# Semaphore waits between the GpSimd constant fills of a pipelined cross-attention and FFN kernel

A Trainium2 kernel in raw Bass, reviewed for correctness before it was run.

## The reference

~~~python
import numpy as np
import jax
import jax.numpy as jnp
def _softmax(x, axis=-1):
    return jax.nn.softmax(x, axis=axis)
def _gelu(x):
    return jax.nn.gelu(x, approximate=True)
def _silu(x):
    return jax.nn.silu(x)
def _sigmoid(x):
    return jax.nn.sigmoid(x)
def _layernorm(x, axis=-1, eps=1e-05):
    m = jnp.mean(x, axis=axis, keepdims=True)
    v = jnp.var(x, axis=axis, keepdims=True)
    return (x - m) / jnp.sqrt(v + eps)
def _scatter_add(tgt, idx, src, axis=0):
    return tgt.at[idx].add(src)
def _segment_sum(src, seg, n):
    return jax.ops.segment_sum(src, seg, n)
kernel_name = 'mk_xattn_ffn_d1_seqx_r2_882e9a'
def setup_inputs(seed: int=0):
    np.random.seed(seed)
    _w = jnp.asarray
    def _rec_inputs():
        import jax
        import jax.numpy as jnp
        _rk = jax.random.key(seed)
        x = -0.0002928 + 1 * jax.random.normal(jax.random.fold_in(_rk, 1), (4, 2048, 512), jnp.float32)
        _lenS = 2048 - jax.random.randint(jax.random.fold_in(_rk, 7), (4,), 0, max(1, 2048 // 4) + 1, jnp.int32)
        _lenS2 = 128 - jax.random.randint(jax.random.fold_in(_rk, 8), (4,), 0, max(1, 128 // 4) + 1, jnp.int32)
        _ctx_768P = jax.random.normal(jax.random.fold_in(_rk, 11), (4, 16, 384), jnp.float32)
        _ctx_768c = jax.random.dirichlet(jax.random.fold_in(_rk, 511), 0.3 * jnp.ones((16,), jnp.float32), (4, 128))
        _ctx_768t = jnp.einsum('bsk,bkd->bsd', _ctx_768c, _ctx_768P)
        _ctx_768t = _ctx_768t * jax.lax.rsqrt(jnp.mean(jnp.square(_ctx_768t)) + 1e-12) * 0.953939
        ctx_768 = 2.09791e-05 + 1.00001 * (_ctx_768t + 0.3 * jax.random.normal(jax.random.fold_in(_rk, 611), (4, 128, 384), jnp.float32))
        return (x, ctx_768)
    x, ctx_768 = _rec_inputs()
    def _L0_xattn_setup():
        import jax, jax.numpy as jnp
        import numpy as np
        N_HEADS = 16
        DIMS = 512
        D_CTX = 384
        HEAD = DIMS // N_HEADS
        key = jax.random.key(seed)
        ks = jax.random.split(key, 10)
        s_q = 1.0 / np.sqrt(DIMS)
        s_c = 1.0 / np.sqrt(D_CTX)
        return {'x': jax.random.normal(ks[0], (2, 1024, DIMS), jnp.float32), 'context': jax.random.normal(ks[1], (2, 1024, D_CTX), jnp.float32), 'w_q': jax.random.normal(ks[2], (DIMS, DIMS), jnp.float32) * s_q, 'b_q': jax.random.normal(ks[3], (DIMS,), jnp.float32) * 0.01, 'w_k': jax.random.normal(ks[4], (D_CTX, DIMS), jnp.float32) * s_c, 'b_k': jax.random.normal(ks[5], (DIMS,), jnp.float32) * 0.01, 'w_v': jax.random.normal(ks[6], (D_CTX, DIMS), jnp.float32) * s_c, 'b_v': jax.random.normal(ks[7], (DIMS,), jnp.float32) * 0.01, 'w_o': jax.random.normal(ks[8], (DIMS, DIMS), jnp.float32) * s_q, 'b_o': jax.random.normal(ks[9], (DIMS,), jnp.float32) * 0.01}
    _L0_xattn_all = _L0_xattn_setup()
    _L0_xattn_in = {k: v for k, v in _L0_xattn_all.items() if k in ('w_q', 'b_q', 'w_k', 'b_k', 'w_v', 'b_v', 'w_o', 'b_o')}
    del _L0_xattn_all
    def _L0_ffn_setup():
        import jax, jax.numpy as jnp
        import numpy as np
        INPUT_SIZE = 512
        OUTPUT_SIZE = 512
        key = jax.random.key(seed)
        kx, kt, kp, ktn, kpn = jax.random.split(key, 5)
        x = jax.random.normal(kx, (8, 1024, INPUT_SIZE), dtype=jnp.float32)
        theta = jax.random.normal(kt, (INPUT_SIZE, OUTPUT_SIZE), dtype=jnp.float32) * 0.02
        phi = jax.random.normal(kp, (INPUT_SIZE, OUTPUT_SIZE), dtype=jnp.float32) * 0.02
        theta_noise = jax.random.normal(ktn, (INPUT_SIZE, OUTPUT_SIZE), dtype=jnp.float32) * 0.01
        phi_noise = jax.random.normal(kpn, (INPUT_SIZE, OUTPUT_SIZE), dtype=jnp.float32) * 0.01
        return {'x': x, 'theta': theta, 'phi': phi, 'theta_noise': theta_noise, 'phi_noise': phi_noise}
    _L0_ffn_all = _L0_ffn_setup()
    _L0_ffn_in = {k: v for k, v in _L0_ffn_all.items() if k in ('theta', 'phi', 'theta_noise', 'phi_noise')}
    del _L0_ffn_all
    return {'x': x, 'ctx_768': ctx_768, 'L0_xattn_w_q': _L0_xattn_in['w_q'], 'L0_xattn_b_q': _L0_xattn_in['b_q'], 'L0_xattn_w_k': _L0_xattn_in['w_k'], 'L0_xattn_b_k': _L0_xattn_in['b_k'], 'L0_xattn_w_v': _L0_xattn_in['w_v'], 'L0_xattn_b_v': _L0_xattn_in['b_v'], 'L0_xattn_w_o': _L0_xattn_in['w_o'], 'L0_xattn_b_o': _L0_xattn_in['b_o'], 'L0_ffn_theta': _L0_ffn_in['theta'], 'L0_ffn_phi': _L0_ffn_in['phi'], 'L0_ffn_theta_noise': _L0_ffn_in['theta_noise'], 'L0_ffn_phi_noise': _L0_ffn_in['phi_noise']}
def reference(x, ctx_768, L0_xattn_w_q, L0_xattn_b_q, L0_xattn_w_k, L0_xattn_b_k, L0_xattn_w_v, L0_xattn_b_v, L0_xattn_w_o, L0_xattn_b_o, L0_ffn_theta, L0_ffn_phi, L0_ffn_theta_noise, L0_ffn_phi_noise):
    import jax
    import jax.numpy as jnp
    def _L0_xattn_ref(x, context, w_q, b_q, w_k, b_k, w_v, b_v, w_o, b_o):
        import jax, jax.numpy as jnp
        import numpy as np
        N_HEADS = 16
        DIMS = 512
        D_CTX = 384
        HEAD = DIMS // N_HEADS
        B, Lq, D = x.shape
        q = x @ w_q + b_q
        k = context @ w_k + b_k
        v = context @ w_v + b_v
        q = q.reshape(B, Lq, N_HEADS, HEAD)
        k = k.reshape(B, -1, N_HEADS, HEAD)
        v = v.reshape(B, -1, N_HEADS, HEAD)
        scale = 1.0 / np.sqrt(HEAD).astype(np.float32)
        scores = jnp.einsum('bqhd,bkhd->bhqk', q, k) * scale
        weights = jax.nn.softmax(scores, axis=-1)
        out = jnp.einsum('bhqk,bkhd->bqhd', weights, v).reshape(B, Lq, D)
        return out @ w_o + b_o
    def _L0_ffn_ref(x, theta, phi, theta_noise, phi_noise):
        import jax, jax.numpy as jnp
        import numpy as np
        INPUT_SIZE = 512
        OUTPUT_SIZE = 512
        real = jnp.einsum('bti,io->bto', x, jnp.cos(theta + theta_noise))
        imag = jnp.einsum('bti,io->bto', x, jnp.sin(phi + phi_noise))
        return jnp.sqrt(real * real + imag * imag)
    x = x + _L0_xattn_ref(_layernorm(x, axis=-1), ctx_768, L0_xattn_w_q, L0_xattn_b_q, L0_xattn_w_k, L0_xattn_b_k, L0_xattn_w_v, L0_xattn_b_v, L0_xattn_w_o, L0_xattn_b_o)
    x = x + _L0_ffn_ref(_layernorm(x, axis=-1), L0_ffn_theta, L0_ffn_phi, L0_ffn_theta_noise, L0_ffn_phi_noise)
    return x
_drawn_inputs = setup_inputs
def setup_inputs(seed=0):
    import zlib
    import numpy as np
    out = dict(_drawn_inputs(seed))
    spreads = {}
    factors = {'L0_xattn_b_q': 36.444,
     'L0_xattn_b_k': 64.0,
     'L0_xattn_b_v': 6.792,
     'L0_xattn_b_o': 6.531,
     'L0_ffn_theta': 8.0,
     'L0_ffn_theta_noise': 8.0}
    for name, (base, spread) in spreads.items():
        noise = np.random.default_rng([zlib.crc32(name.encode()), seed]).standard_normal(out[name].shape)
        drawn = base * np.exp(spread * noise) if base else spread * noise
        out[name] = jnp.asarray(drawn.astype(out[name].dtype))
    for name, factor in factors.items():
        out[name] = (out[name] * factor).astype(out[name].dtype)
    return out
~~~

## The kernel before

This version failed with a data race:

~~~text
RaceCondition: Serialization hazard (Pool instruction with Q7 core 6 writing SBUF partitions 96-111 then Pool instruction with Q7 core 0 writing SBUF partitions 96-111): the earlier instruction is Pool instruction #9 and engine Pool is only synchronized with Pool instructions through #5 when the current instruction issues; two Q7 cores both reading, or both writing, the same 16 SBUF partitions at the same time can corrupt data and hang the Pool engine (seen on trn2 hardware). Make the Pool engine wait for the earlier instruction's completion before it issues the current one.
Earlier instruction:
I-348 :  PL Memset out=[dt.float32@minus_half_set:[[4, 128], [1, 4]]] mode=Const constant=3204448256  update:S[consts_made]++1
Current instruction:
I-349 :  PL Memset out=[dt.float32@kstack_set+786432:[[8192, 1], [1, 8192]]] mode=Const constant=1065353216  update:S[consts_made]++1
~~~

~~~python
from contextlib import ExitStack
import concourse.bass as bass
from concourse import mybir
ALU = mybir.AluOpType
ACT = mybir.ActivationFunctionType
AX = mybir.AxisListType
F32 = mybir.dt.float32
F32R = mybir.dt.float32r
P = 128
NB = 4
LQ = 2048
LK = 128
D = 512
DC = 384
NH = 16
HD = D // NH
T = 256
SUB = T // P
NT = NB * LQ // T
FT = D // P
CT = DC // P
HG = P // HD
NG = NH // HG
PAIRS = NH // 2
SCALE = float(HD) ** -0.5
LN_EPS = 1e-5
KROWS = 3 * HD + 1
MAXROW = 3 * HD
PI = 3.14159265358979
TWO_PI_HI = 6.28125
TWO_PI_MID = 0.0019350051879882812
TWO_PI_LO = 2 * PI - TWO_PI_HI - TWO_PI_MID
ROUND = 1.5 * 2.0 ** 23
SIN_MAX = 3.1415925
CONSTS = 5
ANGLE_STEPS = 8
FIRST = -2
LOOP_FIRST = 1
LOOP_TURNS = 7
LAST = NT
class Tile:
    def __init__(self, turn, c):
        self.turn, self.c = turn, c
        self.static = isinstance(turn, int)
    def __add__(self, n):
        return Tile(self.turn, self.c + n)
    @property
    def exists(self):
        return not self.static or 0 <= self.c < NT
    @property
    def batch(self):
        return self.c % NB
    @property
    def chunk(self):
        return self.turn + self.c // NB
    def count(self, per, n):
        return self.turn * (NB * per) + (self.c * per + n)
def wait(eng, sem, tile, per, n):
    if tile.static and tile.c * per + n <= 0:
        return
    eng.wait_ge(sem, tile.count(per, n))
def steps(eng, step):
    for c in range(FIRST, LOOP_FIRST):
        step(Tile(0, c))
    with eng.Fori(0, LOOP_TURNS) as turn:
        for c in range(LOOP_FIRST, LOOP_FIRST + NB):
            step(Tile(turn, c))
    for c in range(LOOP_FIRST + NB * LOOP_TURNS, LAST + 1):
        step(Tile(0, c))
def xattn_ffn(nc, x, ctx_768, w_q, b_q, w_k, b_k, w_v, b_v, w_o, b_o, theta, phi, theta_noise, phi_noise, out):
    with ExitStack() as stack:
        def sb(name, shape, dt=F32):
            return stack.enter_context(nc.sbuf_tensor(name, shape, dt))
        def ps(name, shape):
            return stack.enter_context(nc.psum_tensor(name, shape, F32))
        def sem(name):
            return stack.enter_context(nc.semaphore(name))
        ident = sb("ident", [P, P])
        ones = sb("ones", [P, HD])
        wq = sb("wq", [P, 2, FT, D], F32R)
        wo = sb("wo", [P, 2, FT, D], F32R)
        wcos = sb("wcos", [P, 2, FT, D], F32R)
        wsin = sb("wsin", [P, 2, FT, D], F32R)
        kstack = sb("kstack", [P, HG, NG, NB, LK], F32R)
        v_sb = sb("v_sb", [P, NB, D])
        bq_col = sb("bq_col", [P, FT])
        bk_col = sb("bk_col", [P, FT])
        bo_row = sb("bo_row", [P, D])
        minus_half = sb("minus_half", [P, 2 * SUB])
        kmask = sb("kmask", [P, NG, HG, LK], F32R)
        xres = sb("xres", [P, NB, SUB, D])
        xn = sb("xn", [P, 2, SUB, D])
        xt1 = sb("xt1", [P, 2, FT, T], F32R)
        xt2 = sb("xt2", [P, 2, FT, T], F32R)
        qt = sb("qt", [P, 2, NG, T], F32R)
        qstack = sb("qstack", [P, HG, NG, T], F32R)
        probs = sb("probs", [P, 4, 2, T])
        rden = sb("rden", [P, T])
        att = sb("att", [P, T])
        att_t = sb("att_t", [P, 2, FT, T], F32R)
        sq_real = sb("sq_real", [P, SUB, D])
        sq_imag = sb("sq_imag", [P, D])
        stats = sb("stats", [P, 2 * SUB, 6])
        meanvar = sb("meanvar", [P, 2 * SUB, 2])
        vareps = sb("vareps", [P, 2 * SUB])
        rstd = sb("rstd", [P, 2 * SUB])
        rowmax = sb("rowmax", [P, SUB, NH])
        negmax = sb("negmax", [NH, T], F32R)
        ctx_in = probs[:].rearrange("p a b n -> p (a b n)")[:, 0:NB * DC].rearrange("p (b c) -> p b c", b=NB)
        ctx_t = xn[:].rearrange("p a s d -> p (a s) d")[:, 0:CT, :]
        bv_row = sq_imag
        raw = [xres[:, 2 * i:2 * i + 2].rearrange("p b s d -> p (b s) d") for i in range(2)]
        raw += [probs[:].rearrange("p a b n -> p (a b n)").rearrange("p (f d) -> p f d", f=FT),
                xn[:].rearrange("p a s d -> p (a s) d")]
        kt_hi = xt1[:].rearrange("p a f t -> p (a f t)").rearrange("p (g b k) -> p g b k", g=NG, b=NB)
        kt_lo = xt2[:].rearrange("p a f t -> p (a f t)").rearrange("p (g b k) -> p g b k", g=NG, b=NB)
        gen = ps("gen", [P, 4, 512])
        scores = ps("scores", [P, 2, 2, T])
        num = ps("num", [P, 2, T])
        den = ps("den", [P, 2, T])
        consts_made = sem("consts_made")
        passed = sem("passed")
        ident_zero = sem("ident_zero")
        ctx_loaded = sem("ctx_loaded")
        wk_loaded = sem("wk_loaded")
        wv_loaded = sem("wv_loaded")
        bias_loaded = sem("bias_loaded")
        raw_loaded = [sem(f"raw{i}_loaded") for i in range(4)]
        ctxt_mm = sem("ctxt_mm")
        ctxt_ready = sem("ctxt_ready")
        kt_mm = sem("kt_mm")
        kthi_ready = sem("kthi_ready")
        ktlo_ready = sem("ktlo_ready")
        v_mm = sem("v_mm")
        v_ready = sem("v_ready")
        kstack_loaded = sem("kstack_loaded")
        whi_ready = sem("whi_ready")
        wlo_ready = sem("wlo_ready")
        angle_step = sem("angle_step")
        trig_ready = sem("trig_ready")
        x_loaded = [sem(f"x_loaded{b}") for b in range(NB)]
        out_stored = [sem(f"out_stored{b}") for b in range(NB)]
        bn_done = sem("bn_done")
        bn2_done = sem("bn2_done")
        stats_ready = sem("stats_ready")
        vareps_ready = sem("vareps_ready")
        rstd_ready = sem("rstd_ready")
        xn1_ready = sem("xn1_ready")
        xn2_ready = sem("xn2_ready")
        xb_ready = sem("xb_ready")
        tr1_mm = sem("tr1_mm")
        xt1_hi = sem("xt1_hi")
        xt1_ready = sem("xt1_ready")
        q_mm = sem("q_mm")
        q_hi = sem("q_hi")
        q_ready = sem("q_ready")
        qstack_loaded = sem("qstack_loaded")
        kmask_ready = sem("kmask_ready")
        smax_mm = sem("smax_mm")
        max_ready = sem("max_ready")
        maxt_mm = sem("maxt_mm")
        negmax_ready = sem("negmax_ready")
        negmax_loaded = sem("negmax_loaded")
        st_mm = sem("st_mm")
        exp_done = sem("exp_done")
        pv_mm = sem("pv_mm")
        rden_ready = sem("rden_ready")
        att_done = sem("att_done")
        att_hi = sem("att_hi")
        att_ready = sem("att_ready")
        wo_mm = sem("wo_mm")
        x2_ready = sem("x2_ready")
        tr2_mm = sem("tr2_mm")
        xt2_hi = sem("xt2_hi")
        xt2_ready = sem("xt2_ready")
        ffn_mm = sem("ffn_mm")
        sq_done = sem("sq_done")
        sum_ready = sem("sum_ready")
        root_ready = sem("root_ready")
        result_ready = sem("result_ready")
        x_tiles = x.rearrange("b (i p s) f -> b i p s f", p=P, s=SUB)
        out_tiles = out.rearrange("b (i p s) f -> b i p s f", p=P, s=SUB)
        def rows(w):
            return w.rearrange("(f p) n -> p f n", p=P)
        block = stack.enter_context(nc.Block())
        @block.sync
        def _(sp):
            sp.dma_start(ctx_in, ctx_768.rearrange("b p c -> p b c")).then_inc(ctx_loaded, 16)
            sp.dma_start(raw[0][:, 0:CT, :], rows(w_k)).then_inc(wk_loaded, 16)
            sp.dma_start(raw[1][:, 0:CT, :], rows(w_v)).then_inc(wv_loaded, 16)
            sp.dma_start(bq_col[:], b_q.rearrange("(f p) -> p f", p=P), allow_slow_non_contiguous=True).then_inc(bias_loaded, 16)
            sp.dma_start(bk_col[:], b_k.rearrange("(f p) -> p f", p=P), allow_slow_non_contiguous=True).then_inc(bias_loaded, 16)
            sp.dma_start(bv_row[:], b_v.partition_broadcast(P)).then_inc(bias_loaded, 16)
            sp.dma_start(bo_row[:], b_o.partition_broadcast(P)).then_inc(bias_loaded, 16)
            sp.wait_ge(ctxt_mm, CT)
            sp.dma_start(raw[2], rows(w_q)).then_inc(raw_loaded[2], 16)
            sp.wait_ge(kt_mm, NG)
            sp.dma_start(raw[0], rows(theta)).then_inc(raw_loaded[0], 16)
            sp.wait_ge(v_mm, NB)
            sp.dma_start(raw[1], rows(theta_noise)).then_inc(raw_loaded[1], 16)
            sp.dma_start(raw[3], rows(w_o)).then_inc(raw_loaded[3], 16)
            sp.wait_ge(kthi_ready, NG)
            sp.wait_ge(ktlo_ready, NG)
            for j in range(HG):
                for i, part in enumerate((kt_hi, kt_hi, kt_lo)):
                    sp.dma_start(kstack[HD * i:HD * (i + 1), j].bitcast(F32),
                                 part[HD * j:HD * (j + 1)].bitcast(F32)).then_inc(kstack_loaded, 16)
            sp.wait_ge(wlo_ready, 2)
            sp.dma_start(raw[2], rows(phi)).then_inc(raw_loaded[2], 16)
            sp.dma_start(raw[3], rows(phi_noise)).then_inc(raw_loaded[3], 16)
            sp.wait_ge(wlo_ready, 3)
            sp.dma_start(xres[:, 0], x_tiles[0, 0]).then_inc(x_loaded[0], 16)
            def step(s):
                new, done, load = s + 1, s + -1, s + 3
                if new.exists:
                    wait(sp, q_ready, new, 2, 2)
                    sp.sem_inc(passed, 1)
                    wait(sp, st_mm, s, PAIRS, PAIRS)
                    for j in range(HG):
                        for i, part in enumerate((0, 1, 0)):
                            sp.dma_start(qstack[HD * i:HD * (i + 1), j].bitcast(F32),
                                         qt[HD * j:HD * (j + 1), part].bitcast(F32)).then_inc(qstack_loaded, 16)
                    wait(sp, negmax_ready, new, 1, 1)
                    sp.dma_start(qstack[MAXROW:MAXROW + 1].rearrange("p j g t -> p (j g) t").bitcast(F32),
                                 negmax[:].bitcast(F32)).then_inc(negmax_loaded, 16)
                if done.exists:
                    wait(sp, result_ready, done, SUB, SUB)
                    sp.sem_inc(passed, 1)
                    sp.dma_start(out_tiles[done.batch, done.chunk], xres[:, done.batch]).then_inc(out_stored[done.batch], 16)
                if load.exists:
                    if done.exists:
                        sp.wait_ge(out_stored[done.batch], 16 * (done.chunk + 1))
                        sp.sem_inc(passed, 1)
                    sp.dma_start(xres[:, load.batch], x_tiles[load.batch, load.chunk]).then_inc(x_loaded[load.batch], 16)
            steps(sp, step)
            for b in range(NB):
                sp.wait_ge(out_stored[b], 16 * NT // NB)
        @block.gpsimd
        def _(pool):
            pool.memset(ident[:], 0.0).then_inc(ident_zero, 1)
            pool.wait_ge(ident_zero, 1)
            pool.affine_select(out=ident[:], in_=ident[:], compare_op=ALU.not_equal, fill=1.0, base=0,
                               pattern=[[-1, P]], channel_multiplier=1).then_inc(consts_made, 1)
            pool.memset(ones[:], 1.0).then_inc(consts_made, 1)
            pool.memset(minus_half[:], -0.5).then_inc(consts_made, 1)
            pool.memset(kstack[MAXROW:MAXROW + 1].bitcast(F32), 1.0).then_inc(consts_made, 1)
            pool.memset(kmask[:].bitcast(F32), 0.0).then_inc(consts_made, 1)
            pool.wait_ge(consts_made, CONSTS)
            pool.wait_ge(bias_loaded, 64)
            def step(s):
                new, done = s + 2, s + -1
                lo, hi = 0 if new.exists else SUB, 2 * SUB if s.exists else SUB
                if new.exists or s.exists:
                    wait(pool, stats_ready, new, 1, 1)
                    wait(pool, xn1_ready, new, 1, 0)
                    wait(pool, xn2_ready, done, 1, 1)
                    pool.sem_inc(passed, 1)
                    pool.tensor_scalar(vareps[:, lo:hi], meanvar[:, lo:hi, 1], LN_EPS, None, ALU.add).then_inc(vareps_ready, 1)
                    wait(pool, vareps_ready, new, 1, 1)
                    pool.tensor_tensor(rstd[:, lo:hi], vareps[:, lo:hi], minus_half[:, lo:hi], ALU.pow).then_inc(rstd_ready, 1)
                if new.exists:
                    wait(pool, xn1_ready, new, 1, 1)
                    for w in range(SUB):
                        last = pool.tensor_tensor(xres[:, new.batch, w], xres[:, new.batch, w], bo_row[:], ALU.add)
                    last.then_inc(xb_ready, 1)
                if done.exists:
                    wait(pool, root_ready, done, 1, 1)
                    for w in range(SUB):
                        pool.tensor_tensor(xres[:, done.batch, w], xres[:, done.batch, w], sq_real[:, w],
                                           ALU.add).then_inc(result_ready, 1)
            steps(pool, step)
        @block.scalar
        def _(act):
            for c in range(CT):
                act.wait_ge(ctxt_mm, c + 1)
                act.activation(ctx_t[:, c, :], gen[:, c, :], ACT.Copy).then_inc(ctxt_ready, 1)
            act.wait_ge(bias_loaded, 64)
            for g in range(NG):
                act.wait_ge(kt_mm, g + 1)
                act.activation(kt_hi[:, g].rearrange("p b k -> p (b k)"), gen[:, g, :], ACT.Identity,
                               bias=bk_col[:, g:g + 1]).then_inc(kthi_ready, 1)
            for i, (src, w) in enumerate(((2, wq), (3, wo))):
                act.wait_ge(raw_loaded[src], 16)
                act.activation(w[:, 0], raw[src], ACT.Copy).then_inc(whi_ready, 1)
            for i, (src, w) in enumerate(((0, wcos), (2, wsin))):
                act.wait_ge(angle_step, ANGLE_STEPS * (i + 1))
                act.activation(raw[src], raw[src], ACT.Sin).then_inc(trig_ready, 1)
                act.wait_ge(trig_ready, i + 1)
                act.activation(w[:, 0], raw[src], ACT.Copy).then_inc(whi_ready, 1)
            act.wait_ge(kstack_loaded, 16 * 3 * HG)
            act.wait_ge(consts_made, CONSTS)
            def step(s):
                q_tile, t1, ffn = s + 1, s + 2, s + -1
                if s.exists:
                    for k in range(PAIRS):
                        wait(act, st_mm, s, PAIRS, k + 1)
                        wait(act, pv_mm, s, NG, k // 2 - 1)
                        act.activation(probs[:, k % 4], scores[:, k % 2], ACT.Exp, scale=SCALE).then_inc(exp_done, 1)
                if q_tile.exists:
                    wait(act, qstack_loaded, s, 16 * 3 * HG, 16 * 3 * HG)
                    wait(act, smax_mm, s, SUB * NG, SUB * NG)
                    for k in range(2):
                        wait(act, q_mm, q_tile, 2, k + 1)
                        for i in range(2):
                            g = 2 * k + i
                            last = act.activation(qt[:, 0, g], gen[:, 1 + k, T * i:T * (i + 1)], ACT.Identity,
                                                  bias=bq_col[:, g:g + 1])
                        last.then_inc(q_hi, 1)
                def square(u):
                    wait(act, ffn_mm, ffn, 2 * SUB, u + 1)
                    if u == 0:
                        wait(act, result_ready, ffn, SUB, 0)
                    if u % 2:
                        wait(act, sum_ready, ffn, SUB, u // 2)
                    act.activation(sq_imag[:] if u % 2 else sq_real[:, u // 2], gen[:, (1, 2, 3, 3)[u], :],
                                   ACT.Square).then_inc(sq_done, 1)
                if ffn.exists:
                    for u in range(3):
                        square(u)
                if t1.exists:
                    wait(act, smax_mm, q_tile, SUB * NG, SUB * NG)
                    for j in range(HG):
                        last = act.activation(kmask[HD * j:HD * (j + 1), :, j, :],
                                              kstack[0:HD, j, :, t1.batch, :].bitcast(F32), ACT.Copy)
                    last.then_inc(kmask_ready, 1)
                    wait(act, q_mm, q_tile, 2, 2)
                    for k in range(2):
                        wait(act, tr1_mm, t1, 2, k + 1)
                        act.activation(xt1[:, 0, 2 * k:2 * k + 2].rearrange("p f t -> p (f t)"), gen[:, k, :],
                                       ACT.Copy).then_inc(xt1_hi, 1)
                if q_tile.exists:
                    wait(act, maxt_mm, q_tile, 1, 1)
                    wait(act, negmax_loaded, s, 16, 16)
                    act.activation(negmax[:], gen[0:NH, 2, 0:T], ACT.Copy, scale=-1.0).then_inc(negmax_ready, 1)
                if ffn.exists:
                    square(3)
                if s.exists:
                    wait(act, ffn_mm, ffn, 2 * SUB, 2 * SUB)
                    for k in range(2):
                        wait(act, tr2_mm, s, 2, k + 1)
                        act.activation(xt2[:, 0, 2 * k:2 * k + 2].rearrange("p f t -> p (f t)"), gen[:, k, :],
                                       ACT.Copy).then_inc(xt2_hi, 1)
                if ffn.exists:
                    wait(act, sum_ready, ffn, SUB, SUB)
                    act.activation(sq_real[:], sq_real[:], ACT.Sqrt).then_inc(root_ready, 1)
            steps(act, step)
        @block.vector
        def _(dve):
            dve.wait_ge(bias_loaded, 64)
            for g in range(NG):
                dve.wait_ge(kthi_ready, g + 1)
                dve.scalar_tensor_tensor(kt_lo[:, g].rearrange("p b k -> p (b k)"), gen[:, g, :], bk_col[:, g:g + 1],
                                         kt_hi[:, g].rearrange("p b k -> p (b k)").bitcast(F32),
                                         ALU.add, ALU.subtract).then_inc(ktlo_ready, 1)
            for b in range(NB):
                dve.wait_ge(v_mm, b + 1)
                dve.tensor_tensor(v_sb[:, b], gen[:, b, :], bv_row[:], ALU.add).then_inc(v_ready, 1)
            for i, (src, w) in enumerate(((2, wq), (3, wo))):
                dve.wait_ge(whi_ready, i + 1)
                dve.tensor_tensor(w[:, 1], raw[src], w[:, 0].bitcast(F32), ALU.subtract).then_inc(wlo_ready, 1)
            for i, (a, b, offset, w) in enumerate(((0, 1, PI / 2, wcos), (2, 3, 0.0, wsin))):
                y, k = raw[a], raw[b]
                n = ANGLE_STEPS * i
                dve.wait_ge(raw_loaded[a], 16 if a < 2 else 32)
                dve.wait_ge(raw_loaded[b], 16 if b < 2 else 32)
                dve.tensor_tensor(y, y, k, ALU.add).then_inc(angle_step, 1)
                dve.wait_ge(angle_step, n + 1)
                dve.tensor_scalar(k, y, 1.0 / (2 * PI), offset / (2 * PI), ALU.mult, ALU.add).then_inc(angle_step, 1)
                dve.wait_ge(angle_step, n + 2)
                dve.tensor_scalar(k, k, ROUND, ROUND, ALU.add, ALU.subtract).then_inc(angle_step, 1)
                for m, part in enumerate((TWO_PI_HI, TWO_PI_MID, TWO_PI_LO)):
                    dve.wait_ge(angle_step, n + 3 + m)
                    dve.scalar_tensor_tensor(y, k, -part, y, ALU.mult, ALU.add).then_inc(angle_step, 1)
                dve.wait_ge(angle_step, n + 6)
                dve.tensor_scalar(y, y, offset, SIN_MAX, ALU.add, ALU.min).then_inc(angle_step, 1)
                dve.wait_ge(angle_step, n + 7)
                dve.tensor_scalar(y, y, -SIN_MAX, None, ALU.max).then_inc(angle_step, 1)
                dve.wait_ge(whi_ready, 3 + i)
                dve.tensor_tensor(w[:, 1], raw[a], w[:, 0].bitcast(F32), ALU.subtract).then_inc(wlo_ready, 1)
            def step(s):
                q_tile, t1, ffn = s + 1, s + 2, s + -1
                if s.exists:
                    wait(dve, wo_mm, s, SUB, 0)
                    for g in range(NG):
                        wait(dve, pv_mm, s, NG, g + 1)
                        wait(dve, att_done, s, NG, g)
                        dve.reciprocal(rden[:], den[:, g % 2]).then_inc(rden_ready, 1)
                        wait(dve, rden_ready, s, NG, g + 1)
                        wait(dve, att_ready, s, NG, g)
                        dve.tensor_tensor(att[:], num[:, g % 2], rden[:], ALU.mult).then_inc(att_done, 1)
                        wait(dve, att_done, s, NG, g + 1)
                        dve.tensor_copy(att_t[:, 0, g], att[:]).then_inc(att_hi, 1)
                        wait(dve, att_hi, s, NG, g + 1)
                        dve.tensor_tensor(att_t[:, 1, g], att[:], att_t[:, 0, g].bitcast(F32),
                                          ALU.subtract).then_inc(att_ready, 1)
                if q_tile.exists:
                    for k in range(2):
                        wait(dve, q_hi, q_tile, 2, k + 1)
                        for i in range(2):
                            g = 2 * k + i
                            last = dve.scalar_tensor_tensor(qt[:, 1, g], gen[:, 1 + k, T * i:T * (i + 1)],
                                                            bq_col[:, g:g + 1], qt[:, 0, g].bitcast(F32),
                                                            ALU.add, ALU.subtract)
                        last.then_inc(q_ready, 1)
                if s.exists:
                    wait(dve, xb_ready, s, 1, 1)
                    for w in range(SUB):
                        wait(dve, wo_mm, s, SUB, w + 1)
                        dve.tensor_tensor(xres[:, s.batch, w], gen[:, (3, 0)[w], :], xres[:, s.batch, w],
                                          ALU.add).then_inc(x2_ready, 1)
                        wait(dve, x2_ready, s, SUB, w + 1)
                        dve.bn_stats(stats[:, SUB + w], xres[:, s.batch, w]).then_inc(bn2_done, 1)
                if t1.exists:
                    dve.wait_ge(x_loaded[t1.batch], 16 * (t1.chunk + 1))
                    for w in range(SUB):
                        dve.bn_stats(stats[:, w], xres[:, t1.batch, w]).then_inc(bn_done, 1)
                    wait(dve, bn_done, t1, SUB, SUB)
                    dve.sem_inc(passed, 1)
                    for w in range(SUB):
                        last = dve.bn_aggr(meanvar[:, w], stats[:, w])
                if s.exists:
                    wait(dve, bn2_done, s, SUB, SUB)
                    dve.sem_inc(passed, 1)
                    for w in range(SUB, 2 * SUB):
                        last = dve.bn_aggr(meanvar[:, w], stats[:, w])
                if t1.exists or s.exists:
                    last.then_inc(stats_ready, 1)
                if q_tile.exists:
                    wait(dve, maxt_mm, s, 1, 1)
                    for i in range(SUB * NG):
                        w, g = i // NG, i % NG
                        wait(dve, smax_mm, q_tile, SUB * NG, i + 1)
                        dve.tensor_reduce(rowmax[:, w].rearrange("p (j g) -> p g j", g=NG)[:, g],
                                          gen[:, (1, 2, 3, 0)[i % 4], :].rearrange("p (j k) -> p j k", j=HG),
                                          AX.X, ALU.max).then_inc(max_ready, 1)
                for tile, part, transposed, ready in ((s, 1, tr2_mm, xn2_ready), (t1, 0, tr1_mm, xn1_ready)):
                    if tile.exists:
                        wait(dve, rstd_ready, t1, 1, 1)
                        wait(dve, stats_ready, t1, 1, 1)
                        wait(dve, transposed, tile, 2, 0)
                        for w in range(SUB):
                            r = SUB * part + w
                            last = dve.tensor_scalar(xn[:, part, w], xres[:, tile.batch, w], meanvar[:, r, 0:1],
                                                     rstd[:, r:r + 1], ALU.subtract, ALU.mult)
                        last.then_inc(ready, 1)
                def add_squares(w):
                    wait(dve, sq_done, ffn, 2 * SUB, 2 * w + 2)
                    dve.tensor_tensor(sq_real[:, w], sq_real[:, w], sq_imag[:], ALU.add).then_inc(sum_ready, 1)
                def transposed_lo(tile, xt, hi_done, ready):
                    for k in range(2):
                        wait(dve, hi_done, tile, 2, k + 1)
                        dve.tensor_tensor(xt[:, 1, 2 * k:2 * k + 2].rearrange("p f t -> p (f t)"), gen[:, k, :],
                                          xt[:, 0, 2 * k:2 * k + 2].rearrange("p f t -> p (f t)").bitcast(F32),
                                          ALU.subtract).then_inc(ready, 1)
                if ffn.exists:
                    add_squares(0)
                if t1.exists:
                    transposed_lo(t1, xt1, xt1_hi, xt1_ready)
                if ffn.exists:
                    add_squares(1)
                if s.exists:
                    transposed_lo(s, xt2, xt2_hi, xt2_ready)
            steps(dve, step)
        @block.tensor
        def _(pe):
            def product3(out_, left, right, k_tiles):
                for f in range(k_tiles):
                    for n, (a, b) in enumerate(((0, 0), (0, 1), (1, 0))):
                        last = pe.matmul(out_, left(a, f), right(b, f), start=(f == 0 and n == 0),
                                         stop=(f == k_tiles - 1 and n == 2))
                return last
            pe.wait_ge(consts_made, CONSTS)
            pe.wait_ge(ctx_loaded, 16)
            for c in range(CT):
                for b in range(NB):
                    last = pe.transpose(gen[:, c, LK * b:LK * (b + 1)], ctx_in[:, b, P * c:P * (c + 1)], ident[:])
                last.then_inc(ctxt_mm, 1)
            pe.wait_ge(ctxt_ready, CT)
            pe.wait_ge(wk_loaded, 16)
            for g in range(NG):
                for c in range(CT):
                    last = pe.matmul(gen[:, g, :], raw[0][:, c, P * g:P * (g + 1)], ctx_t[:, c, :],
                                     start=(c == 0), stop=(c == CT - 1))
                last.then_inc(kt_mm, 1)
            pe.wait_ge(wv_loaded, 16)
            for b in range(NB):
                pe.wait_ge(ktlo_ready, b + 1)
                for c in range(CT):
                    last = pe.matmul(gen[:, b, :], ctx_t[:, c, LK * b:LK * (b + 1)], raw[1][:, c, :],
                                     start=(c == 0), stop=(c == CT - 1))
                last.then_inc(v_mm, 1)
            pe.wait_ge(v_ready, NB)
            pe.wait_ge(wlo_ready, 4)
            def step(s):
                q_tile, t1, ffn = s + 1, s + 2, s + -1
                def pair_scores(k):
                    g, j0 = k // 2, 2 * (k % 2)
                    wait(pe, exp_done, s, PAIRS, k - 1)
                    for i in range(2):
                        last = pe.matmul(scores[:, k % 2, i], kstack[0:KROWS, j0 + i, g, s.batch],
                                         qstack[0:KROWS, j0 + i, g], start=True, stop=True)
                    last.then_inc(st_mm, 1)
                def values(g):
                    wait(pe, exp_done, s, PAIRS, 2 * g + 2)
                    wait(pe, att_done, s, NG, g - 1)
                    for into, weights in ((num, None), (den, ones)):
                        for j in range(HG):
                            h = HG * g + j
                            last = pe.matmul(into[HD * j:HD * (j + 1), g % 2],
                                             ones[:] if weights else v_sb[:, s.batch, HD * h:HD * (h + 1)],
                                             probs[:, (2 * g + j // 2) % 4, j % 2], start=True, stop=True,
                                             tile_position=(0, HD * j))
                    last.then_inc(pv_mm, 1)
                if s.exists:
                    wait(pe, qstack_loaded, s, 16 * 3 * HG, 16 * 3 * HG)
                    wait(pe, negmax_loaded, s, 16, 16)
                    pair_scores(0)
                    pair_scores(1)
                    for g in range(NG):
                        if g + 1 < NG:
                            pair_scores(2 * g + 2)
                            pair_scores(2 * g + 3)
                        values(g)
                if q_tile.exists:
                    wait(pe, xt1_ready, q_tile, 2, 2)
                    for k in range(2):
                        if k == 0:
                            wait(pe, xt2_ready, ffn, 2, 2)
                        else:
                            wait(pe, negmax_ready, s, 1, 1)
                        for i in range(2):
                            g = 2 * k + i
                            last = product3(gen[:, 1 + k, T * i:T * (i + 1)],
                                            lambda a, f: wq[:, a, f, P * g:P * (g + 1)],
                                            lambda b, f: xt1[:, b, f], FT)
                        last.then_inc(q_mm, 1)
                if s.exists:
                    wait(pe, att_ready, s, NG, NG)
                    for w in range(SUB):
                        if w == 0:
                            wait(pe, sq_done, s + -2, 2 * SUB, 2 * SUB)
                        else:
                            wait(pe, xt2_ready, ffn, 2, 1)
                        product3(gen[:, (3, 0)[w], :], lambda a, f: att_t[:, a, f, P * w:P * (w + 1)],
                                 lambda b, f: wo[:, b, f], FT).then_inc(wo_mm, 1)
                if q_tile.exists:
                    wait(pe, kmask_ready, q_tile, 1, 1)
                    wait(pe, q_ready, q_tile, 2, 2)
                    for i in range(SUB * NG):
                        w, g = i // NG, i % NG
                        if i in (2, 3):
                            wait(pe, x2_ready, s, SUB, i - 1)
                        if i >= 4:
                            wait(pe, max_ready, q_tile, SUB * NG, i - 3)
                        pe.matmul(gen[:, (1, 2, 3, 0)[i % 4], :], qt[:, 0, g, P * w:P * (w + 1)],
                                  kmask[:, g].rearrange("p j k -> p (j k)"), start=True, stop=True).then_inc(smax_mm, 1)
                def feed_forward(u):
                    w, weights = u // 2, wsin if u % 2 else wcos
                    if q_tile.exists and u < 3:
                        wait(pe, max_ready, q_tile, SUB * NG, 5 + u)
                    if u == 2:
                        wait(pe, x2_ready, s, SUB, 1) if s.exists else None
                        wait(pe, sq_done, s + -2, 2 * SUB, 2 * SUB)
                    if u == 3:
                        wait(pe, sq_done, ffn, 2 * SUB, 3)
                    product3(gen[:, (1, 2, 3, 3)[u], :], lambda a, f: xt2[:, a, f, P * w:P * (w + 1)],
                             lambda b, f: weights[:, b, f], FT).then_inc(ffn_mm, 1)
                def transposes(part, done):
                    for k in range(2):
                        for f in (2 * k, 2 * k + 1):
                            for w in range(SUB):
                                at = T * (f % 2) + P * w
                                last = pe.transpose(gen[:, k, at:at + P], xn[:, part, w, P * f:P * (f + 1)], ident[:])
                        last.then_inc(done, 1)
                if ffn.exists:
                    wait(pe, xt2_ready, ffn, 2, 2)
                    for u in range(3):
                        feed_forward(u)
                if t1.exists:
                    wait(pe, xn1_ready, t1, 1, 1)
                    if q_tile.exists:
                        wait(pe, max_ready, q_tile, SUB * NG, SUB * NG)
                    if ffn.exists:
                        wait(pe, sq_done, ffn, 2 * SUB, 1)
                    transposes(0, tr1_mm)
                if q_tile.exists:
                    wait(pe, max_ready, q_tile, SUB * NG, SUB * NG)
                    if ffn.exists:
                        wait(pe, sq_done, ffn, 2 * SUB, 2)
                    for w in range(SUB):
                        last = pe.transpose(gen[0:NH, 2, P * w:P * (w + 1)], rowmax[:, w], ident[:])
                    last.then_inc(maxt_mm, 1)
                if ffn.exists:
                    feed_forward(3)
                if s.exists:
                    wait(pe, xn2_ready, s, 1, 1)
                    if t1.exists:
                        wait(pe, xt1_ready, t1, 2, 2)
                    transposes(1, tr2_mm)
            steps(pe, step)
_INS = ["x", "ctx_768", "L0_xattn_w_q", "L0_xattn_b_q", "L0_xattn_w_k", "L0_xattn_b_k", "L0_xattn_w_v",
        "L0_xattn_b_v", "L0_xattn_w_o", "L0_xattn_b_o", "L0_ffn_theta", "L0_ffn_phi",
        "L0_ffn_theta_noise", "L0_ffn_phi_noise"]
def kernel(**inputs):
    import numpy as _np
    import concourse.bacc as _bacc
    from concourse import mybir as _mybir
    from concourse.bass_utils import run_bass_kernel_spmd as _run
    nc = _bacc.Bacc("TRN2", target_bir_lowering=False, num_devices=1)
    arrays, args = {}, []
    for name in _INS:
        a = _np.ascontiguousarray(inputs[name])
        arrays[f"in_{name}_dram"] = a
        args.append(nc.dram_tensor(f"in_{name}_dram", a.shape, _mybir.dt.from_np(a.dtype), kind="ExternalInput").ap())
    shape = _np.shape(inputs["x"])
    args.append(nc.dram_tensor("out_0_dram", shape, _mybir.dt.float32, kind="ExternalOutput").ap())
    xattn_ffn(nc, *args)
    r = _run(nc, [arrays], core_ids=[0])
    return r.results[0]["out_0_dram"]
~~~

## The change

The kernel runs layernorm, 16-head cross-attention and a cos/sin magnitude FFN over 32 tiles of 256 tokens. It is software-pipelined over five engines with hand-placed semaphores and a seven-turn loop. The change orders the GpSimd constant fills: the one-partition fill of the `kstack` row of ones waits for the three earlier constants, and the `kmask` fill waits for that row. No two Q7 cores then write partitions 96-111 at once.

~~~diff
--- before.py
+++ after.py
@@ -242,9 +242,11 @@
             pool.affine_select(out=ident[:], in_=ident[:], compare_op=ALU.not_equal, fill=1.0, base=0,
                                pattern=[[-1, P]], channel_multiplier=1).then_inc(consts_made, 1)
             pool.memset(ones[:], 1.0).then_inc(consts_made, 1)
             pool.memset(minus_half[:], -0.5).then_inc(consts_made, 1)
+            pool.wait_ge(consts_made, 3)
             pool.memset(kstack[MAXROW:MAXROW + 1].bitcast(F32), 1.0).then_inc(consts_made, 1)
+            pool.wait_ge(consts_made, 4)
             pool.memset(kmask[:].bitcast(F32), 0.0).then_inc(consts_made, 1)
             pool.wait_ge(consts_made, CONSTS)
             pool.wait_ge(bias_loaded, 64)
             def step(s):
~~~

## The check

The check is the build for the chip, then a run in the instruction-level simulator with its race detector on. The run must end, and the outputs must be finite and agree with the reference within bounds. The ways it can end:

A. it passes
B. a data race: two accesses to the same memory (SBUF, PSUM or DRAM) that nothing orders, a PSUM bank conflict among them
C. a semaphore race: a wait that different increments can meet, or an increment or clear that is not ordered with a wait and can change what the wait sees
D. deadlock or hang: instructions wait on each other for ever, whether the build finds the cycle, the simulator stops, or the run times out
E. NaN or inf turns up in an output or on the way
F. wrong values: finite, but they differ from the reference by more than the check allows
G. a read of memory that was never written or still holds another tile's data, or an access out of bounds
H. the build refuses the kernel: no space, an operand or instruction that the hardware rules do not allow, or a check of the builder such as low-precision accumulation
I. the chip stops the program with an error

## The review, before the run

**The changed lines.** `affine_select`, `ones` and `minus_half` give `consts_made` 3, the `kstack` row gives 4 and `kmask` gives 5. `wait_ge(consts_made, 3)` therefore needs all three earlier fills, and `wait_ge(consts_made, 4)` needs the row. The reported hazard is closed on both sides. Every later Pool instruction starts at partition 0, so the core-to-partition mapping no longer changes.

**Setup, found safe.**
- `raw[0..3]` overlay `xres`, `probs` and `xn`. Reloads are held by `ctxt_mm`, `kt_mm`, `v_mm` and `wlo_ready`.
- `kt_hi`/`kt_lo` overlay `xt1`/`xt2`. ACT waits for `kstack_loaded` at 192 before overwriting them.
- `kstack` row 96 is disjoint from the DMA rows 0-95.
- SBUF comes to about 209 KB per partition, and PSUM uses exactly 8 banks.

**`gen` banks, found safe.** Each reuse waits for the last reader of the whole bank:
- bank 3 by `sq_done` and `x2_ready`
- bank 0 by `max_ready` and `xt2_ready`
- bank 2 by `negmax_ready`
- bank 1 by `sq_done` and `xt1_ready`

ACT reads a bank before DVE does, ordered by `q_hi`, `xt1_hi` and `xt2_hi`. `scores[:, k % 2]` is one full bank per buffer.

**`num` and `den`: least trust.** `num = ps("num", [P, 2, T])` is 2·256·4 = 2048 bytes per partition, so both buffers `g % 2` share one bank. `den` is the same.
- PE enters `values(g)` after `wait(pe, att_done, s, NG, g - 1)`. For g = 1 that is 4s + 0, so group 0's division need not be finished.
- DVE reads `den[:, 0]` and `num[:, 0]` for group 0 once `pv_mm` reaches 4s + 1, and posts `att_done` 4s + 1 only after the multiply.
- PE's other waits at that point are on `exp_done`. ACT's exponentials wait on PE, not on this DVE work.

So PE writes half 1 of each bank while DVE may be reading half 0, in all four quadrants, with nothing ordering them. The columns are disjoint, but the Trainium skill's "PSUM — Partial Sum Buffer" says the collision goes by bank and 32-partition quadrant, not by address.

The overlap is also likely in time. After `values(0)`, PE has only four short score matmuls before it writes `num` again. DVE needs a reciprocal and then a multiply out of PSUM. This first arises at s = 0.

**Semaphore counts at the tail.** Pool runs `wait(pool, xn1_ready, new, 1, 0)` whenever `new.exists or s.exists`. At s = 31, `new` is tile 33, which does not exist, yet the wait asks for 33. DVE increments `xn1_ready` once per existing `t1`, tiles 0 to 31, so it ends at 32. Pool would stop there, `rstd_ready` would never reach 34, and DVE would stop behind it.

The neighbouring counts are right. `stats_ready`, `vareps_ready` and `rstd_ready` advance once per step from s = -2 to 31, giving 34. `xn2_ready` for tile 30 asks for 31. So even if the shared bank is tolerated, the run cannot end.

**Other ordering, found safe.**
- `qstack` is rewritten after `st_mm`, and `qt` after `qstack_loaded` and `smax_mm`.
- `probs` slots are held by `pv_mm` at k//2 - 1.
- `sq_real` is held by `result_ready`, and `sq_imag` by `sum_ready`.
- The `xres` slot is reloaded only after `out_stored`.
- No cyclic wait was found in the steady step.

**Numerics, found safe.** The hi/lo three-term products line up: stacks (q_hi, q_lo, q_hi) against (k_hi, k_hi, k_lo). The rounded max cancels in the softmax. Angles are range-reduced and clipped before `Sin`.

The shared-bank accesses come at the first attention tile and the unsatisfiable wait at the last, so the former should be reported first if the detector works per bank.

Chances: A 2%, B 60%, C 2%, D 31%, E 1%, F 1%, G 1%, H 1%, I 1%.

Forecast: B.

## The result

The version failed with a data race.

~~~text
PsumBankConflict: PSUM bank conflict (core 0): DVE READ(den) and the earlier PE WRITE(den) both use PSUM bank 7, partitions 0-31, and nothing orders them: the earlier instruction is PE instruction #135 and engine DVE is only synchronized with PE instructions through #126. Two engines may not access one 2048-byte PSUM bank within the same 32-partition quadrant at the same time, reads included and whether or not their bytes overlap (here partitions 0-31 on PE and 0-127 on DVE): the bank is one single-ported RAM per partition and the hardware does not arbitrate. On trn2 the NEFF runs to completion and NRT reports TRAINIUM_NC_ERROR_TYPE_PSUM_COLLISION (NRT_EXEC_COMPLETED_WITH_ERR, code 1004), a colliding read can return corrupted data and a colliding Activation or DVE write is mostly dropped; measured for every pairing of a PE write, an Activation read or write and a DVE read or write in one block, clean across quadrants and across banks. Order the two with a semaphore wait, or put them on different banks. (neuron-cc's scheduler fences such pairs, in a pass concourse does not run; Tile serializes the accesses to each PSUM bank.)
Prior Instruction I-2420 :  PE Matmult out=[dt.float32@den_set+256:[[512, 32], [1, 256]]] in=[dt.float32@probs_set+1024:[[2048, 128], [1, 256]], dt.float32@ones_set:[[32, 128], [1, 32]]] start_tensor_calc=True stop_tensor_calc=True tile_size=(128, 32) tile_position=(0, 0) 
Current Instruction I-1305 : DVE Reciprocal wait:S[pv_mm]>=1 out=[dt.float32@rden_set:[[256, 128], [1, 256]]] in=[dt.float32@den_set:[[512, 128], [1, 256]]]  update:S[rden_ready]++1
~~~

## The repair

A later version passed the same check. Against the failing version:

~~~diff
--- before.py
+++ after.py
@@ -56,9 +56,10 @@
     def count(self, per, n):
         return self.turn * (NB * per) + (self.c * per + n)
 def wait(eng, sem, tile, per, n):
-    if tile.static and tile.c * per + n <= 0:
-        return
-    eng.wait_ge(sem, tile.count(per, n))
+    if not tile.static:
+        eng.wait_ge(sem, tile.count(per, n))
+    elif tile.c * per + n > 0:
+        eng.wait_ge(sem, min(tile.c * per + n, NT * per))
 def steps(eng, step):
     for c in range(FIRST, LOOP_FIRST):
         step(Tile(0, c))
@@ -116,8 +117,7 @@
         kt_lo = xt2[:].rearrange("p a f t -> p (a f t)").rearrange("p (g b k) -> p g b k", g=NG, b=NB)
         gen = ps("gen", [P, 4, 512])
         scores = ps("scores", [P, 2, 2, T])
-        num = ps("num", [P, 2, T])
-        den = ps("den", [P, 2, T])
+        values_sums = ps("values_sums", [P, 2, 2, T])
         consts_made = sem("consts_made")
         passed = sem("passed")
         ident_zero = sem("ident_zero")
@@ -253,12 +253,12 @@
                 new, done = s + 2, s + -1
                 lo, hi = 0 if new.exists else SUB, 2 * SUB if s.exists else SUB
                 if new.exists or s.exists:
-                    wait(pool, stats_ready, new, 1, 1)
+                    pool.wait_ge(stats_ready, new.count(1, 1))
                     wait(pool, xn1_ready, new, 1, 0)
                     wait(pool, xn2_ready, done, 1, 1)
                     pool.sem_inc(passed, 1)
                     pool.tensor_scalar(vareps[:, lo:hi], meanvar[:, lo:hi, 1], LN_EPS, None, ALU.add).then_inc(vareps_ready, 1)
-                    wait(pool, vareps_ready, new, 1, 1)
+                    pool.wait_ge(vareps_ready, new.count(1, 1))
                     pool.tensor_tensor(rstd[:, lo:hi], vareps[:, lo:hi], minus_half[:, lo:hi], ALU.pow).then_inc(rstd_ready, 1)
                 if new.exists:
                     wait(pool, xn1_ready, new, 1, 1)
@@ -386,10 +386,10 @@
                     for g in range(NG):
                         wait(dve, pv_mm, s, NG, g + 1)
                         wait(dve, att_done, s, NG, g)
-                        dve.reciprocal(rden[:], den[:, g % 2]).then_inc(rden_ready, 1)
+                        dve.reciprocal(rden[:], values_sums[:, g % 2, 1]).then_inc(rden_ready, 1)
                         wait(dve, rden_ready, s, NG, g + 1)
                         wait(dve, att_ready, s, NG, g)
-                        dve.tensor_tensor(att[:], num[:, g % 2], rden[:], ALU.mult).then_inc(att_done, 1)
+                        dve.tensor_tensor(att[:], values_sums[:, g % 2, 0], rden[:], ALU.mult).then_inc(att_done, 1)
                         wait(dve, att_done, s, NG, g + 1)
                         dve.tensor_copy(att_t[:, 0, g], att[:]).then_inc(att_hi, 1)
                         wait(dve, att_hi, s, NG, g + 1)
@@ -437,8 +437,8 @@
                                           AX.X, ALU.max).then_inc(max_ready, 1)
                 for tile, part, transposed, ready in ((s, 1, tr2_mm, xn2_ready), (t1, 0, tr1_mm, xn1_ready)):
                     if tile.exists:
-                        wait(dve, rstd_ready, t1, 1, 1)
-                        wait(dve, stats_ready, t1, 1, 1)
+                        dve.wait_ge(rstd_ready, t1.count(1, 1))
+                        dve.wait_ge(stats_ready, t1.count(1, 1))
                         wait(dve, transposed, tile, 2, 0)
                         for w in range(SUB):
                             r = SUB * part + w
@@ -505,11 +505,11 @@
                 def values(g):
                     wait(pe, exp_done, s, PAIRS, 2 * g + 2)
                     wait(pe, att_done, s, NG, g - 1)
-                    for into, weights in ((num, None), (den, ones)):
+                    for part in range(2):
                         for j in range(HG):
                             h = HG * g + j
-                            last = pe.matmul(into[HD * j:HD * (j + 1), g % 2],
-                                             ones[:] if weights else v_sb[:, s.batch, HD * h:HD * (h + 1)],
+                            last = pe.matmul(values_sums[HD * j:HD * (j + 1), g % 2, part],
+                                             ones[:] if part else v_sb[:, s.batch, HD * h:HD * (h + 1)],
                                              probs[:, (2 * g + j // 2) % 4, j % 2], start=True, stop=True,
                                              tile_position=(0, HD * j))
                     last.then_inc(pv_mm, 1)
~~~

## Which parts matter

Each of these was run through the same check:

- only the part of the repair at lines 59 to 61 (from `if tile.static and tile.c * per + n <= 0:`) of the failing version: failed with a data race, as before
- only the part of the repair at lines 256 to 256 (from `wait(pool, stats_ready, new, 1, 1)`) of the failing version: failed with a data race, as before
- only the part of the repair at lines 261 to 261 (from `wait(pool, vareps_ready, new, 1, 1)`) of the failing version: failed with a data race, as before
- the repair without its part at lines 59 to 61 (from `if tile.static and tile.c * per + n <= 0:`) of the failing version: deadlocked ("DeadlockException: Deadlock detected! / simulate(): machine quiescent with 41 timeline(s) still parked — deadlock: /   core 0 I-1169: parked on SemWait { wait: SyncWait { sync_type: semaphore, id: 166, ant_name: Some("sum_ready"), wait_mode: sem_ge_imm, wait_value: Some(61), wait_reg: None }, receive_overhead_ns: 8 }")
- the repair without its part at lines 256 to 256 (from `wait(pool, stats_ready, new, 1, 1)`) of the failing version: failed with a data race ("RaceCondition: Single-core race (core 0) / WRITE(meanvar) without proper synchronization with prior op READ(meanvar) which is Pool instruction #198, but this WRITE is only synchronized with Pool instructions through #193. / Prior Instruction I-473 :  PL TensorScalarPtr out=[dt.float32@vareps_set+2:[[4, 128], [1, 2]]] in=[dt.float32@meanvar_set+5:[[8, 128], [2, 2]], 0.00001] op0=AluOpType.add reverse0=False op1=AluOpType.bypass reverse1=False apply_transpose=False is_tensor_scalar_addr=False is_scalar_tensor_tensor=False is_tensor_tensor_scan=False negate")
- the repair without its part at lines 261 to 261 (from `wait(pool, vareps_ready, new, 1, 1)`) of the failing version: failed with a data race ("RaceCondition: Single-core race (core 0) / READ(vareps) without proper synchronization with prior op WRITE(vareps) which is Pool instruction #198, but this READ is only synchronized with Pool instructions through #193. / Prior Instruction I-473 :  PL TensorScalarPtr out=[dt.float32@vareps_set+2:[[4, 128], [1, 2]]] in=[dt.float32@meanvar_set+5:[[8, 128], [2, 2]], 0.00001] op0=AluOpType.add reverse0=False op1=AluOpType.bypass reverse1=False apply_transpose=False is_tensor_scalar_addr=False is_scalar_tensor_tensor=False is_tensor_tensor_scan=False negate_se")

## Why

**The fault.** `num = ps("num", [P, 2, T])` and `den = ps("den", [P, 2, T])` each take 2·256·4 = 2048 bytes per partition, which is exactly one PSUM bank. The index `g % 2` looks like double buffering, but both halves lie in the same bank. PE enters `values(g)` behind `wait(pe, att_done, s, NG, g - 1)`, which only says that group g − 2 has been divided. Group g − 1 may still be being read. The half it is read from has different columns, but the bank is the same.

**How the message comes about.** DVE's `Reciprocal` waits for `pv_mm` ≥ 1, so it is group 0 of tile 0, reading `den[:, 0]`. PE's write goes to `den_set+256`, which is half 1. Its moving operand is `probs_set+1024`, slot 2, which fits `values(1)` with j = 0.

The numbers agree. If #126 is the last matmul of `values(0)`, the four matmuls of `pair_scores(4)` and `pair_scores(5)` are #127 to #130. The four `num` matmuls of `values(1)` are #131 to #134, and the first `den` matmul is #135. For g = 1 at tile 0 the `att_done` wait has count 0 and is skipped. The `exp_done` waits depend on ACT, not on this DVE read. Nothing orders the pair.

The added Pool waits play no part. The declarations and the `att_done` wait were already in the version before, which stopped at the Pool fills. The new run no longer reports those fills.

**What removes it.** `values_sums = ps("values_sums", [P, 2, 2, T])`, indexed `[:, g % 2, part]`, puts `num` and `den` of one group in one bank and the next group in the other. The unchanged `att_done` wait is then exactly strong enough. DVE posts `att_done` only after both reads of the bank, and the bank's next writer is group g + 2. This is a cure: the two unordered accesses now fall in different banks.

No run applies these lines alone. The repair without its lines 59 to 61 contains them, and that run ends in the deadlock below rather than in the bank conflict. The single-part runs at lines 59 to 61, 256 and 261 leave the race as before.

**A second fault, hidden behind the first.** At s = 31 Pool executes `wait(pool, xn1_ready, new, 1, 0)` with `new` = 33. `xn1_ready` is posted once for each of 32 tiles, so 33 never comes. Later in Pool's code stand the two instructions that lead to `rstd_ready` = 34. In its step 31 DVE waits for that 34 before it reaches `add_squares(0)` of tile 30, which would raise `sum_ready` to 61. ACT waits for 61 in `square(3)` of tile 30.

The run without lines 59 to 61 shows that last wait. The chain back to Pool is read from the code. The clamp `min(tile.c * per + n, NT * per)` cures it.

**What the clamp makes necessary.** `stats_ready`, `vareps_ready` and `rstd_ready` count steps −2 to 31, 34 in all. A clamp at 32 would be too weak for them, so the repair uses `new.count(1, 1)` on Pool and `t1.count(1, 1)` on DVE. The runs without line 256 and without line 261 race on `meanvar` and `vareps`. In the failing version these lines give the same counts as before. The matching DVE lines for `rstd_ready` and `stats_ready` were not tested separately.

**Not settled.** Raising PE's wait to `att_done` with n = g should also order the accesses, at the cost of overlap: not run.

## On a chip

For the bank conflict, yes, if the two accesses overlap in time. Apart from that, the wait for `xn1_ready` 33, as read from the code, cannot be met on a chip either. The Trainium skill's "PSUM — Partial Sum Buffer" and the tool message both report, as measured on trn2, that a TensorE write and a VectorE access in one bank and quadrant end in status 1004, that a colliding read can return wrong data, and that disjoint columns do not help. Nothing shown tells how often these two would actually coincide on hardware.

## The review in hindsight

The review was right, and the tool's message is the pair it named: group 0 read by DVE while PE writes half 1. The deciding step was turning the shape into bytes, "2·256·4 = 2048 bytes per partition, so both buffers `g % 2` share one bank", and then evaluating the wait for g = 1 instead of trusting the alternation of halves. Its "only four short score matmuls" matches the gap from #126 to #131.

It also found the unsatisfiable wait for `xn1_ready` 33 at s = 31. The run of the repair without the clamp bears this out by deadlocking. Choosing between B and D by which comes first in program order was sound, since the bank conflict arises at tile 0. Its count of 34 for `stats_ready`, `vareps_ready` and `rstd_ready` explains why the clamp needs exceptions.

## What to carry to other kernels

When two halves of a PSUM tensor serve as double buffers, multiply the shape out to bytes and check that the two halves share no 2 KiB bank; disjoint columns of one bank do not let two engines work at once. Compare the group that the producer's wait releases with the group that the consumer may still be reading. In a pipelined kernel, evaluate each wait on a tile past the end against the semaphore's final value, because an early race can hide a deadlock in the last steps. A clamp of such waits at the tile count must leave alone semaphores that count steps rather than tiles.
